# A change to a kernel

A Trainium2 kernel in raw Bass. Each change is traced through the code before it is run; then its result is given, and at the end why.

## The inputs

The reference program's inputs, by name, type and shape:

~~~text
L0_attn_x: float32 [2, 2048, 256]
L0_attn_W_q: float32 [256, 256]
L0_attn_W_k: float32 [256, 256]
L0_attn_W_v: float32 [256, 256]
L0_attn_W_o: float32 [256, 256]
L0_ffn_w_router: float32 [256, 16]
L0_ffn_w_fc: float32 [16, 256, 128]
L0_ffn_w_gate: float32 [16, 256, 128]
L0_ffn_w_proj: float32 [16, 128, 256]
L0_c: float32 [2, 256]
L0_wmod: float32 [256, 1536]
L1_attn_Wq: float32 [256, 256]
L1_attn_Wk: float32 [256, 256]
L1_attn_Wv: float32 [256, 256]
L1_attn_Wo: float32 [256, 256]
L1_ffn_W_qkv: float32 [256, 768]
L1_ffn_b_qkv: float32 [768]
L1_ffn_W_gate: float32 [256, 8]
L1_ffn_b_gate: float32 [8]
L1_ffn_W_experts: float32 [8, 256, 256]
L1_ffn_b_experts: float32 [8, 256]
L1_c: float32 [2, 256]
L1_wmod: float32 [256, 1536]
~~~

## The kernel

This version passes the check below. Parts that the changes do not touch are left out, as marked.

~~~python
from collections import namedtuple
from contextlib import ExitStack
import numpy as np
import concourse.bass as bass
from concourse import mybir
ALU = mybir.AluOpType
ACT = mybir.ActivationFunctionType
AX = mybir.AxisListType
F32 = mybir.dt.float32
BF16 = mybir.dt.bfloat16
F32R = mybir.dt.float32r
I32 = mybir.dt.int32
U32 = mybir.dt.uint32
ds = bass.ds
P = 128
B, T, D = 2, 2048, 256
# ... lines 17 to 19 left out
G = 512
TPG = G // P
GPB = T // G
KH = D // P
# ... lines 24 to 31 left out
XROWS = SHIFT0 + LOROWS
HROWS = 64
# ... lines 34 to 36 left out
E1 = 8
# ... lines 38 to 63 left out
def load_and_modulate(nc, m, io):
    with ExitStack() as ctx:
        sb, pb, sem = allocators(ctx, nc, "mod")
# ... lines 67 to 81 left out
        def _(sp):
            sp.dma_start(cT[:], io.c_t).then_inc(c_loaded, 16)
            sp.dma_start(wmod[:, 0], io.wmod[:, 0]).then_inc(w_loaded, 16)
            sp.dma_start(wmod[:, 1], io.wmod[:, 1]).then_inc(w_loaded, 16)
            xt = io.x.rearrange("(t p) d -> p t d", p=P)
            sp.dma_start(m.ident[:], io.ident).then_inc(consts_loaded, 16)
            sp.dma_start(m.triu[:], io.triu).then_inc(consts_loaded, 16)
            sp.dma_start(m.iota[:], io.iota).then_inc(consts_loaded, 16)
            for b in range(B):
                sp.dma_start(m.x[:, b * TPB:(b + 1) * TPB], xt[:, b * TPB:(b + 1) * TPB]).then_inc(m.x_loaded[b], 16)
# ... lines 92 to 102 left out
        def _(pe):
# ... lines 104 to 106 left out
            for layer in range(2):
                for v, idx in enumerate((0, 1, 3, 4)):
# ... lines 109 to 116 left out
            for layer in range(2):
                for v, idx in enumerate((2, 5)):
# ... lines 119 to 159 left out
def ln_buffers(ctx, nc, tag, ring=1):
    sb, pb, sem = allocators(ctx, nc, tag)
    return named(
        stats=sb("ln_stats", [P, TPG, 6]), mv=sb("ln_mv", [P, TPG, 2]), std=sb("ln_std", [P, TPG]),
        rstd=sb("ln_rstd", [P, TPG]), z=sb("ln_z", [P, TPG, D]), hT=sb("ln_hT", [P, ring * KH, G]),
        zT=pb("ln_zT", [P, KH, G]),
        stats_done=sem("ln_stats_done"), var_ready=sem("ln_var_ready"), std_ready=sem("ln_std_ready"),
        rstd_ready=sem("ln_rstd_ready"), z_ready=sem("ln_z_ready"), zT_ready=sem("ln_zT_ready"),
        h_ready=sem("ln_h_ready"))
def ln_stats(nc, dve, m, ln, n, tile):
    settle(dve, m)
    for t in range(TPG):
        nc.vector.bn_stats(ln.stats[:, t], m.x[:, ds(tile + t, 1)].rearrange("p a d -> p (a d)")).then_inc(ln.stats_done, 1)
# ... lines 173 to 176 left out
def ln_normalize(nc, dve, m, ln, n, tile, z_free):
# ... lines 178 to 182 left out
    for t in range(TPG):
        nc.vector.tensor_scalar(ln.z[:, t], m.x[:, ds(tile + t, 1)].rearrange("p a d -> p (a d)"),
                                ln.mv[:, t, 0:1], ln.rstd[:, t:t + 1], ALU.subtract, ALU.mult).then_inc(ln.z_ready, 1)
def ln_tensor(nc, pe, m, ln, n):
    pe.wait_ge(ln.h_ready, n * KH)
    for t in range(TPG):
        pe.wait_ge(ln.z_ready, n * TPG + t + 1)
        for half in range(KH):
# ... lines 191 to 195 left out
def ln_shift(nc, act, m, ln, n, b, layer, which, h_free=lambda: None, slot=0):
    act.wait_ge(ln.zT_ready, n + 1)
    h_free()
    for half in range(KH):
        shift = m.modv[:, layer, 2 * which, half, ds(b, 1)]
        scale = m.modv[:, layer, 2 * which + 1, half, ds(b, 1)]
        dst = ln.hT[:, ds(slot * KH + half, 1)].rearrange("p a n -> p (a n)")
        nc.scalar.activation(dst, ln.zT[:, half], ACT.Identity, bias=shift, scale=scale).then_inc(ln.h_ready, 1)
def split_buffers(ctx, nc, tag):
    sb, pb, sem = allocators(ctx, nc, tag)
    return named(
        whole=sb("sp_whole", [P, 4, G]), parts=sb("sp_parts", [P, 4, NPART, G], F32R),
        whole_ready=sem("sp_whole_ready"), hi_ready=sem("sp_hi_ready"),
        lo_ready=sem("sp_lo_ready"), stored=sem("sp_stored"))
def split_scalar_hi(nc, act, sp, n, a):
    act.wait_ge(sp.whole_ready, n * 4 + a + 1)
    act.wait_ge(sp.stored, n * (16 * 4 * NPART))
    nc.scalar.activation(sp.parts[:, a, 0], sp.whole[:, a], ACT.Copy).then_inc(sp.hi_ready, 1)
def split_vector_lo(nc, dve, sp, n, a):
    dve.wait_ge(sp.hi_ready, n * 4 + a + 1)
    nc.vector.tensor_tensor(sp.parts[:, a, 1], sp.whole[:, a], sp.parts[:, a, 0].bitcast(F32), ALU.subtract).then_inc(sp.lo_ready, 1)
def split_store(sync, io, sp, n, b, q, paired):
    for a in range(4):
        sync.wait_ge(sp.lo_ready, n * 4 + a + 1)
        r = a % 2
        for part, (dram, row0) in enumerate((((io.q_hi, 0), (io.q_lo, NSHIFT)), ((io.k_hi, 0), (io.k_lo, 0)))[a // 2]):
            rows = dram[ds(b, 1)].rearrange("a h c t -> (a h) c t")[:, row0:row0 + HD, ds(q * G, G)]
# ... lines 223 to 226 left out
            sync.dma_start(dst, sp.parts[:, a, part].bitcast(F32)).then_inc(sp.stored, 16)
def store_values(sync, io, va, v_copied, v_stored, n, b, q):
    sync.wait_ge(v_copied, n * 2 + 2)
    for g in range(NHG):
        dst = io.v_rows[ds(b, 1), g].rearrange("a p t n -> (a p) t n")[:, ds(q * TPG, TPG)]
        sync.dma_start(dst, va[:, :, g * VROW:(g + 1) * VROW]).then_inc(v_stored, 16)
def project_layer0(nc, m, io):
    with ExitStack() as ctx:
        sb, pb, sem = allocators(ctx, nc, "qkv0")
        ln, sp = ln_buffers(ctx, nc, "qkv0", ring=2), split_buffers(ctx, nc, "qkv0")
# ... lines 237 to 239 left out
        prod = sb("prod", [P, 4, G])
        va = sb("va", [P, TPG, NH * AUG])
        qk_ps = pb("qk_ps", [P, 4, G])
        v_ps = pb("v_ps", [P, TPG, D])
        loaded, ones_set = sem("loaded"), sem("ones_set")
# ... lines 245 to 248 left out
        def _(sync):
            sync.dma_start(w_qk[:], io.l0_wqk).then_inc(loaded, 16)
            sync.dma_start(w_v[:], io.l0_wv).then_inc(loaded, 16)
            sync.dma_start(cos[:], io.cos).then_inc(loaded, 16)
            sync.dma_start(sin[:], io.sin).then_inc(loaded, 16)
            with sync.Fori(0, B) as b:
                with sync.Fori(0, GPB) as q:
                    n = group_of(b, q)
                    store_values(sync, io, va, v_copied, v_stored, n, b, q)
                    split_store(sync, io, sp, n, b, q, paired=True)
            sync.wait_ge(v_stored, B * GPB * 16 * NHG)
            sync.wait_ge(sp.stored, B * GPB * 16 * 4 * NPART)
# ... lines 261 to 264 left out
        def _(dve):
# ... lines 266 to 268 left out
            dve.wait_ge(loaded, 64)
            dve.wait_ge(m.x_loaded[1], 16)
            with dve.Fori(0, B) as b:
                with dve.Fori(0, GPB) as q:
# ... lines 273 to 276 left out
                    c, s = cos[:, ds(q * G, G)], sin[:, ds(q * G, G)]
                    for a in range(2):
                        dve.wait_ge(qk_ready, n * 4 + 2 * a + 2)
                        dve.wait_ge(sp.whole_ready, n * 4 + 2 * a)
                        for r, (src, by) in enumerate(((0, c), (1, s), (0, s), (1, c))):
                            nc.vector.tensor_tensor(prod[:, r], qk_ps[:, 2 * a + src], by, ALU.mult).then_inc(prod_ready, 1)
                        dve.wait_ge(prod_ready, n * 8 + 4 * a + 4)
                        dve.wait_ge(sp.lo_ready, n * 4)
                        nc.vector.tensor_tensor(sp.whole[:, 2 * a], prod[:, 0], prod[:, 1], ALU.subtract).then_inc(sp.whole_ready, 1)
                        nc.vector.tensor_tensor(sp.whole[:, 2 * a + 1], prod[:, 2], prod[:, 3], ALU.add).then_inc(sp.whole_ready, 1)
                    for a in range(4):
                        split_vector_lo(nc, dve, sp, n, a)
        @block.scalar
        def _(act):
# ... lines 291 to 293 left out
            with act.Fori(0, B) as b:
                with act.Fori(0, GPB) as q:
# ... lines 296 to 298 left out
                    for a in range(2):
                        split_scalar_hi(nc, act, sp, n, a)
                    ln_shift(nc, act, m, ln, n + 1, b_next, 0, 0, lambda: act.wait_ge(v_ready, n * 2), (n + 1) % 2)
                    act.wait_ge(v_stored, n * (16 * NHG))
                    for pair in range(2):
                        act.wait_ge(v_ready, n * 2 + pair + 1)
                        dst = va[:, 2 * pair:2 * pair + 2].rearrange("p t (h c) -> p t h c", c=AUG)[:, :, :, 0:HD]
                        src = v_ps[:, 2 * pair:2 * pair + 2].rearrange("p t (h c) -> p t h c", c=HD)
                        nc.scalar.activation(dst, src, ACT.Copy).then_inc(v_copied, 1)
                    for a in range(2, 4):
                        split_scalar_hi(nc, act, sp, n, a)
        @block.tensor
        def _(pe):
            ln_tensor(nc, pe, m, ln, 0)
            pe.wait_ge(loaded, 64)
            with pe.Fori(0, B * GPB // 2) as i:
                for slot in range(2):
                    n = 2 * i + slot
                    h = ln.hT[:, slot * KH:(slot + 1) * KH]
                    pe.wait_ge(ln.h_ready, n * KH + KH)
                    pe.wait_ge(prod_ready, n * 8)
                    for a in range(4):
                        for kh in range(KH):
                            last = nc.tensor.matmul(qk_ps[:, a], w_qk[:, kh, a * P:(a + 1) * P], h[:, kh],
# ... lines 323 to 335 left out
LEAD = 8
# ... lines 337 to 341 left out
def softmax_attention(nc, m, io, tag, zero_slots=False):
    with ExitStack() as ctx:
        sb, pb, sem = allocators(ctx, nc, tag)
        QR = 4
        q_sb = sb("q_sb", [P, QR, PAIRS, G], F32R)
# ... lines 347 to 349 left out
        probs = sb("probs", [P, 2, HG, G])
# ... lines 351 to 354 left out
        o_sb = sb("o_sb", [P, G])
        inv = sb("inv", [P, TPG, HG])
        s_ps = pb("s_ps", [P, SB, G])
        max_ps = pb("max_ps", [P, 2, 2, G])
        o_ps = pb("o_ps", [P, G])
# ... lines 360 to 385 left out
        def load_q(eng, it, j):
            for half in range(2):
                row = half * HROWS
                for row0, rows, dram in ((0, HD, q_hi), (HD, HD, q_hi), (SHIFT0, LOROWS, q_lo)):
                    src = dram[ds(it, 1), j // GPB, half].rearrange("a c p t -> (a c) p t")
                    eng.dma_start(q_raw[row + row0:row + row0 + rows, j % QR],
                                  src[:, :, (j % GPB) * G:(j % GPB + 1) * G]).then_inc(q_loaded[j % QR], 16)
        def load_k(eng, it, g):
            for half in range(2):
                row = half * HROWS
                for row0, dram in ((0, k_hi), (HD, k_lo), (SHIFT0 + NSHIFT, k_hi)):
                    src = dram[ds(it, 1), g, half].rearrange("a c p t -> (a c) p t")
                    eng.dma_start(k_raw[row + row0:row + row0 + HD, g % 2], src).then_inc(k_loaded[g % 2], 16)
        def load_v(eng, it, g):
            eng.dma_start(v_sb[:, g % 2], vd[ds(it, 1), g].rearrange("a p t n -> (a p) t n")).then_inc(v_loaded[g % 2], 16)
        def store_shift(eng, n, j):
# ... lines 402 to 404 left out
            for part in range(NSHIFT):
                for half in range(2):
                    row = half * HROWS + SHIFT0 + part
                    dst = q_raw[row:row + 1, j % QR].rearrange("r p (t b i) -> r (p t) b i", b=P // CUTS, i=CUTS)
                    src = io.shift.rearrange("(b r h c) i -> r h c b i", r=NSHIFT, h=2, c=PAIRS * TPG)
                    eng.dma_start(dst, src[part:part + 1, half]).then_inc(shift_stored, 16)
# ... lines 411 to 437 left out
        def _(pool):
            for half in range(2):
                row = half * HROWS + SHIFT0
                nc.gpsimd.memset(k_raw[row:row + NSHIFT], -1.0).then_inc(rows_set, 1)
# ... lines 442 to 451 left out
        def _(pe):
            def maxima(used, r, j, k, it2):
# ... lines 454 to 460 left out
                pair, tile, part = k // (TPG * GPB), k // GPB % TPG, k % GPB
                for half in range(2):
                    rows = slice(half * HROWS, half * HROWS + XROWS)
                    last = nc.tensor.matmul(max_ps[:, r, half], q_sb[rows, j % QR, pair, tile * P:(tile + 1) * P],
                                            k_sb[rows, j // GPB % 2, pair, part * G:(part + 1) * G], start=True, stop=True)
# ... lines 466 to 469 left out
            def scores(n, j, u, h, first=False):
# ... lines 471 to 478 left out
                pair, rows = h // 2, slice(h % 2 * HROWS, h % 2 * HROWS + XROWS)
                nc.tensor.matmul(s_ps[:, (j * EXPS + u * HG + h) % SB], k_sb[rows, j // GPB % 2, pair, u * P:(u + 1) * P],
                                 q_sb[rows, j % QR, pair], start=True, stop=True).then_inc(s_ready, 1)
            def values(n, j, u, it, part):
                if part == 0:
# ... lines 484 to 489 left out
                cols = slice(part * (G // 2), (part + 1) * (G // 2))
                for h in range(HG):
                    last = nc.tensor.matmul(o_ps[32 * h:32 * h + AUG, cols], v_sb[:, j // GPB % 2, u, h * AUG:(h + 1) * AUG],
                                            probs[:, u % 2, h, cols], start=(u == 0 and part == 0), stop=(u == KT - 1),
                                            skip_group_check=True)
                if part == 1:
# ... lines 496 to 509 left out
            with pe.Fori(0, NIT) as it:
                for j in range(NB):
                    n = it * NB + j
                    for u in range(KT):
                        def ahead(i):
                            k, slot = 2 * (u + LEAD) + i, slot_of(j, u, i)
                            g = j + 1 + k // MAXI
                            return maxima(FIRST + it * SLOTS_IT + slot, slot % 2, g % NB, k % MAXI, it + g // NB)
# ... lines 518 to 522 left out
                        def values_behind(part):
                            if u > 0:
                                values(n, j, u - 1, it, part)
                            elif j > 0:
                                values(n - 1, j - 1, KT - 1, it, part)
# ... lines 528 to 538 left out
                        if u == RESULT_AT and j > 0:
                            slot = slot_of(j, u, 2)
                            turn_result(n - 1, FIRST + it * SLOTS_IT + slot, slot % 2)
                for part in range(2):
                    values(n, NB - 1, KT - 1, it, part)
                turn_result(n, FIRST + it * SLOTS_IT + SLOTS_IT - 1, (SLOTS_IT - 1) % 2)
        @block.scalar
        def _(act):
# ... lines 547 to 551 left out
            def copy_result(n, it, j):
                act.wait_ge(pv_done, (n + 1) * KT)
                act.wait_ge(slot_ready, result_ready(it, j))
                nc.scalar.activation(o_sb[:], o_ps[:], ACT.Copy).then_inc(o_copied, 1)
# ... lines 556 to 571 left out
        def _(dve):
# ... lines 573 to 575 left out
            def row_maxima(n, j, s, taken):
                if s == 0:
                    dve.wait_ge(slot_taken, taken)
                    for half in range(2):
                        parts = part_max[:, j % 2, :, half].rearrange("p (a c) -> p a c", c=GPB)
                        ins = nc.vector.reduce_max(row_max[:, half * PAIRS * TPG:(half + 1) * PAIRS * TPG], parts, AX.X)
# ... lines 582 to 585 left out
                elif s == 2:
                    dve.wait_ge(rowmax_step, n * 3 + 2)
                    nc.vector.tensor_tensor(max_parts[:, CUTS // 2:CUTS], row_max[:], max_parts[:, 0:CUTS // 2].bitcast(F32),
                                            ALU.subtract).then_inc(rowmax_step, 1)
# ... lines 590 to 594 left out
            def divide(n, it, j, used, r):
# ... lines 596 to 600 left out
                dst = m.att[:, ds(it, 1), (j % GPB) * TPG:(j % GPB + 1) * TPG, cols].rearrange("p a t (h c) -> p (a t) h c", h=HG)
# ... lines 602 to 608 left out
            with dve.Fori(0, NIT) as it:
                for j in range(NB):
                    n = it * NB + j
                    for u in range(KT):
                        for i in range(2):
                            k, slot = 2 * (u + LEAD) + i, slot_of(j, u, i)
                            max_take(FIRST + it * SLOTS_IT + slot, slot % 2, j + 1 + k // MAXI, k % MAXI)
                            if u >= KT - LEAD:
                                row_maxima(n + 1, j + 1, k % MAXI, slots_until(it, j, KT - LEAD - 1, 1))
                        if u == RESULT_AT and j > 0:
                            slot = slot_of(j, u, 2)
                            divide(n - 1, it, j - 1, FIRST + it * SLOTS_IT + slot, slot % 2)
                divide(n, it, NB - 1, FIRST + it * SLOTS_IT + SLOTS_IT - 1, (SLOTS_IT - 1) % 2)
            dve.wait_ge(slot_taken, FIRST + NIT * SLOTS_IT)
def wo_buffers(ctx, nc, tag, aT_ps=None, y_ps=None):
    sb, pb, sem = allocators(ctx, nc, tag)
    return named(
        a=sb("wo_a", [P, TPG, D]), aT=sb("wo_aT", [P, KH, G]), y=sb("wo_y", [P, TPG, D]), w=sb("wo_w", [P, KH, D]),
        aT_ps=pb("wo_aT_ps", [P, KH, G]) if aT_ps is None else aT_ps,
# ... lines 628 to 634 left out
        for half in range(KH):
# ... lines 636 to 641 left out
        for kh in range(KH):
# ... lines 643 to 646 left out
def wo_scalar(nc, act, wo, n):
    act.wait_ge(wo.a_turned, n + 1)
    act.wait_ge(wo.y_ready, n * 2)
    for half in range(KH):
        nc.scalar.activation(wo.aT[:, half], wo.aT_ps[:, half], ACT.Copy).then_inc(wo.aT_copied, 1)
def wo_vector(nc, dve, m, wo, n, b, layer):
    for pair in range(2):
        dve.wait_ge(wo.y_ready, n * 2 + pair + 1)
        gate = m.gates[:, layer, 0, ds(b, 1)].broadcast_to([P, 2, D])
        nc.vector.tensor_tensor(wo.y[:, 2 * pair:2 * pair + 2], wo.y_ps[:, 2 * pair:2 * pair + 2], gate, ALU.mult).then_inc(wo.y_scaled, 1)
    for pair in range(2):
        dve.wait_ge(wo.y_scaled, n * 2 + pair + 1)
        xs = m.x[:, ds(n * TPG + 2 * pair, 2)]
        nc.vector.tensor_tensor(xs, xs, wo.y[:, 2 * pair:2 * pair + 2], ALU.add).then_inc(wo.x_added, 1)
# ... lines 661 to 663 left out
    sb, pb, sem = allocators(ctx, nc, tag)
# ... lines 665 to 672 left out
def route_vector(nc, dve, m, rt, n, logits_ps, bias=None):
# ... lines 674 to 689 left out
    nc.vector.tensor_tensor(rt.logits[:], rt.p[:], wide(rt.mx[:]), ALU.subtract).then_inc(rt.shifted, 1)
# ... lines 691 to 712 left out
def finish_attention0_and_dispatch(nc, m, io):
    with ExitStack() as ctx:
        sb, pb, sem = allocators(ctx, nc, "post0")
        N, S = B * GPB, 2 * TPB
        w, w_gated, w_router = sb("w", [P, KH, D]), sb("w_gated", [P, B, KH, D]), sb("w_router", [P, KH, E0])
        aT, hT = sb("aT", [P, KH, G]), sb("hT", [P, 2, KH, G])
        stats, mv = sb("stats", [P, 2, TPG, 6]), sb("mv", [P, N, TPG, 2])
        std, rstd = sb("std", [P, N, TPG]), sb("rstd", [P, N, TPG])
        aT_ps, y_ps, zT_ps = pb("aT_ps", [P, KH, G]), pb("y_ps", [P, TPG, D]), pb("zT_ps", [P, KH, G])
# ... lines 722 to 728 left out
        before = [sb(f"before{i}", [P, S, E0]) for i in range(2)]
# ... lines 730 to 732 left out
        loaded, w_ready, ones_set = sem("loaded"), sem("w_ready"), sem("ones_set")
        a_turned, aT_copied, y_ready, x_added = sem("a_turned"), sem("aT_copied"), sem("y_ready"), sem("x_added")
        stats_done, var_ready, std_ready, rstd_ready = sem("stats_done"), sem("var_ready"), sem("std_ready"), sem("rstd_ready")
        z_ready, zT_ready, h_ready, logits_ready = sem("z_ready"), sem("zT_ready"), sem("h_ready"), sem("logits_ready")
# ... lines 737 to 740 left out
        def _(sync):
            sync.dma_start(w[:], io.l0_wo).then_inc(loaded, 16)
            sync.dma_start(w_router[:], io.w_router).then_inc(loaded, 16)
# ... lines 744 to 756 left out
        def _(pe):
# ... lines 758 to 773 left out
            def turn_normed(n):
                pe.wait_ge(h_ready, n * KH)
# ... lines 776 to 780 left out
            def route(n):
                pe.wait_ge(h_ready, n * KH + KH)
                for t in range(TPG):
                    for kh in range(KH):
                        last = nc.tensor.matmul(logits_ps[:, n // GPB, 0, n % GPB * TPG + t], hT[:, n % 2, kh, t * P:(t + 1) * P], w_router[:, kh],
# ... lines 786 to 795 left out
            pe.wait_ge(loaded, 32)
# ... lines 797 to 813 left out
        def _(act):
            def copy_turned(n):
                act.wait_ge(a_turned, n + 1)
                act.wait_ge(y_ready, n * 2)
                for half in range(KH):
                    nc.scalar.activation(aT[:, half], aT_ps[:, half], ACT.Copy).then_inc(aT_copied, 1)
# ... lines 820 to 822 left out
            def shift(n):
# ... lines 824 to 826 left out
                for half in range(KH):
                    nc.scalar.activation(hT[:, n % 2, half], zT_ps[:, half], ACT.Identity, bias=m.modv[:, 0, 2, half, n // GPB:n // GPB + 1],
                                         scale=m.modv[:, 0, 3, half, n // GPB:n // GPB + 1]).then_inc(h_ready, 1)
# ... lines 830 to 844 left out
        def _(dve):
# ... lines 846 to 851 left out
            def add(n):
                for pair in range(2):
                    dve.wait_ge(y_ready, n * 2 + pair + 1)
                    xs = m.x[:, n * TPG + 2 * pair:n * TPG + 2 * pair + 2]
                    nc.vector.tensor_tensor(xs, xs, y_ps[:, 2 * pair:2 * pair + 2], ALU.add).then_inc(x_added, 1)
# ... lines 857 to 864 left out
            def normalize(n):
# ... lines 866 to 868 left out
                for t in range(TPG):
                    nc.vector.tensor_scalar(m.z_all[:, n * TPG + t], m.x[:, n * TPG + t], mv[:, n, t, 0:1], rstd[:, n, t:t + 1],
                                            ALU.subtract, ALU.mult).then_inc(z_ready, 1)
            wide = lambda a: a.unsqueeze(2).broadcast_to([P, TPB, E0])
            def shift_logits(b):
# ... lines 874 to 876 left out
                nc.vector.tensor_tensor(logits[:], probs[:], wide(mx[:]), ALU.subtract).then_inc(shifted, 1)
# ... lines 878 to 917 left out
            dve.wait_ge(loaded, 32)
# ... lines 919 to 932 left out
def run_experts(nc, m, io):
    with ExitStack() as ctx:
        sb, pb, sem = allocators(ctx, nc, "moe")
        ET = B * CAP // P
        NSL = B * CAP
# ... lines 938 to 940 left out
        hT = sb("hT", [P, KH, NSL])
# ... lines 942 to 945 left out
        loaded = [sem(f"loaded{r}") for r in range(2)]
        stored = [sem(f"stored{r}") for r in range(2)]
        turned, h_ready, gf_ready, silu_ready, hid_ready = sem("turned"), sem("h_ready"), sem("gf_ready"), sem("silu_ready"), sem("hid_ready")
# ... lines 949 to 952 left out
        def _(sync):
            def load(e, r):
                sync.dma_start(rows[:, r], tiles(io.slot_rows)[ds(e, 1)].rearrange("a p t d -> (a p) t d")).then_inc(loaded[r], 16)
                sync.dma_start(w_gf[:, r], io.w_gate_fc[ds(e, 1)].rearrange("a p k n -> (a p) k n")).then_inc(loaded[r], 16)
                sync.dma_start(w_pr[:, r], io.w_proj[ds(e, 1)].rearrange("a p n -> (a p) n")).then_inc(loaded[r], 16)
# ... lines 958 to 964 left out
        def _(pool):
            with pool.Fori(0, E0 // 2) as i:
                for r in range(2):
                    e = i * 2 + r
                    pool.wait_ge(y_scaled, e * 2 + 2)
                    pool.dma_start(tiles(io.slot_out)[ds(e, 1)].rearrange("a p t d -> (a p) t d"), y[:, r]).then_inc(stored[r], 16)
# ... lines 971 to 973 left out
        def _(pe):
            def turn(e, i, r):
                pe.wait_ge(loaded[r], 48 * (i + 1))
                pe.wait_ge(h_ready, e * 2 * KH)
# ... lines 978 to 981 left out
            def expert(i, r, last_one=False):
                e = i * 2 + r
                pe.wait_ge(h_ready, (e + 1) * 2 * KH)
                pe.wait_ge(hid_ready, e)
                for v in range(2):
                    for kh in range(KH):
                        last = nc.tensor.matmul(gf_ps[:, v], w_gf[:, r, kh, v * HID:(v + 1) * HID], hT[:, kh],
# ... lines 989 to 1005 left out
        def _(act):
            def shift(e):
                act.wait_ge(turned, e + 1)
                act.wait_ge(gf_ready, e * 2)
                for half in range(KH):
                    for b in range(B):
                        cols = slice(b * CAP, (b + 1) * CAP)
                        nc.scalar.activation(hT[:, half, cols], rT_ps[:, half, cols], ACT.Identity,
                                             bias=m.modv[:, 0, 2, half, b:b + 1],
                                             scale=m.modv[:, 0, 3, half, b:b + 1]).then_inc(h_ready, 1)
# ... lines 1016 to 1038 left out
def linear_attention(nc, m, io):
    with ExitStack() as ctx:
        sb, pb, sem = allocators(ctx, nc, "lin")
        ln = ln_buffers(ctx, nc, "lin")
        HV = NHH * AUG
        HW = P // HG
        qk_ps = pb("qk_ps", [P, 4, G])
# ... lines 1046 to 1049 left out
        wo = wo_buffers(ctx, nc, "lin", qk_ps[:, 0:2], ln.zT[:].rearrange("p a n -> p (a n)").rearrange("p (t d) -> p t d", d=D))
        w_qk, w_v = sb("w_qk", [P, KH, 2 * D]), sb("w_v", [P, KH, D])
        head_of, parity = sb("head_of", [P, NHH]), sb("parity", [P, 2])
        qkT = sb("qkT", [P, 4, G])
        q_one = sb("q_one", [P, 2, 2, G])
# ... lines 1055 to 1064 left out
        loaded, ones_set = sem("loaded"), sem("ones_set")
# ... lines 1066 to 1074 left out
        def _(sync):
            sync.dma_start(w_qk[:], io.l1_wqk).then_inc(loaded, 16)
            sync.dma_start(w_v[:], io.l1_wv).then_inc(loaded, 16)
            sync.dma_start(head_of[:], io.head_of).then_inc(loaded, 16)
            sync.dma_start(parity[:], io.parity).then_inc(loaded, 16)
            sync.dma_start(wo.w[:], io.l1_wo).then_inc(loaded, 16)
# ... lines 1081 to 1094 left out
        def _(pe):
            def tokens_kv(n, t):
# ... lines 1097 to 1100 left out
                for kh in range(KH):
                    nc.tensor.matmul(kv_ps[:, 0:D], ln.hT[:, kh, tok], w_v[:, kh], start=(kh == 0), stop=(kh == KH - 1))
# ... lines 1103 to 1107 left out
            def scores(n, t):
# ... lines 1109 to 1114 left out
                for half in range(2):
                    for r in range(HG):
                        rows = slice(32 * r, 32 * r + 32)
                        last = nc.tensor.matmul(qk_ps[:, r, half * 2 * P:(half + 1) * 2 * P], qkT[rows, 2 + half, tok],
                                                q_one[rows, half, :, tok], start=True, stop=True, skip_group_check=True)
                last.then_inc(s_ready, 1)
            def values(c, t, part):
                pe.wait_ge(masked_ready, c * 2 + part + 1)
                for g in (part, 2 + part):
                    for h in range(HG):
                        hh = g * HG + h
                        last = nc.tensor.matmul(o_ps[HW * h:HW * h + AUG, g], va[:, t % 2, hh * AUG:(hh + 1) * AUG],
                                                masked[:, t % 2, 2 * part + h // 2, g // 2 * 2 + h % 2], start=False, stop=True,
# ... lines 1128 to 1135 left out
            def project(halves):
                for a in halves:
                    for kh in range(KH):
                        last = nc.tensor.matmul(qk_ps[:, a], w_qk[:, kh, a * P:(a + 1) * P], ln.hT[:, kh],
# ... lines 1140 to 1142 left out
            pe.wait_ge(loaded, 80)
            pe.wait_ge(ones_set, 1)
            pe.wait_ge(ln.h_ready, KH)
            project(K_HALVES)
            with pe.Fori(0, B) as b:
                with pe.Fori(0, GPB) as q:
# ... lines 1149 to 1191 left out
                    pe.wait_ge(ln.h_ready, (n + 2) * KH)
# ... lines 1193 to 1195 left out
        def _(act):
            def part_heads(n):
                for half in range(2):
                    act.wait_ge(qk_copied, n * 4 + 3 + half)
                    for one in range(2):
                        ins = nc.scalar.activation(q_one[:, half, one], qkT[:, half], ACT.Copy, scale=parity[:, one:one + 1])
                    ins.then_inc(one_ready, 1)
            def copy_sums(c):
                act.wait_ge(o_ready, c + 1)
                act.wait_ge(o_turned, c)
                nc.scalar.activation(o_sb[:], o_ps[:], ACT.Copy).then_inc(o_copied, 1)
            act.wait_ge(ones_set, 1)
            act.wait_ge(loaded, 80)
            ln_root(nc, act, m, ln, 0)
            ln_shift(nc, act, m, ln, 0, 0, 1, 0)
            with act.Fori(0, B) as b:
                with act.Fori(0, GPB) as q:
# ... lines 1213 to 1215 left out
                    for t in range(TPG):
                        c = n * TPG + t
                        act.wait_ge(kv_ready, c + 1)
                        nc.scalar.activation(va[:, t % 2].rearrange("p (h c) -> p h c", c=AUG)[:, :, 0:HD],
                                             kv_ps[:, 0:D].rearrange("p (h c) -> p h c", c=HD), ACT.Copy).then_inc(v_copied, 1)
                        nc.scalar.activation(k_tok[:, t % 2], kv_ps[:, D:2 * D], ACT.Copy).then_inc(k_copied, 1)
# ... lines 1222 to 1227 left out
        @block.vector
        def _(dve):
            def add_rows(n, b, tile, k):
                for t in range(TPG):
                    if k == 0:
                        dve.wait_ge(rows_in[t], 32 * (n + 1))
                    else:
                        dve.wait_ge(row_added, n * 2 * TPG + t + 1)
                    x = m.x[:, ds(tile + t, 1)].rearrange("p a d -> p (a d)")
                    p = m.top_p[:, ds(b, 1), k, ds(tile % TPB + t, 1)].rearrange("p a t -> p (a t)")
                    nc.vector.scalar_tensor_tensor(x, got[:, t, k], p, x, ALU.mult, ALU.add).then_inc(row_added, 1)
            def relu(halves, n, first):
                for i, a in enumerate(halves):
                    dve.wait_ge(qk_ready, n * 4 + first + i + 1)
                    nc.vector.tensor_scalar(qkT[:, a], qk_ps[:, a], 0.0, EPS_LIN, ALU.max, ALU.add).then_inc(qk_copied, 1)
            def divide(n, t):
                c = n * TPG + t
                heads = turn_ps.rearrange("p g (h c) -> p (g h) c", c=HW)
                dve.wait_ge(o_turned, c + 1)
                nc.vector.tensor_scalar(den[:], heads[:, :, HD], EPS_LIN, None, ALU.add).then_inc(den_step, 1)
                dve.wait_ge(den_step, c * 2 + 1)
                nc.vector.reciprocal(den[:], den[:]).then_inc(den_step, 1)
                dve.wait_ge(den_step, c * 2 + 2)
                if t == 0:
                    dve.wait_ge(wo.a_turned, n)
                nc.vector.tensor_tensor(wo.a[:, t].rearrange("p (h c) -> p h c", c=HD), heads[:, :, 0:HD],
                                        den[:].unsqueeze(2).broadcast_to([P, NH, HD]), ALU.mult).then_inc(wo.a_ready, 1)
            def group(b, q, last_one=False):
                n = group_of(b, q)
                b_next, tile = next_group(b, q)
                dve.wait_ge(o_ready, n * TPG)
                relu(Q_HALVES, n, 2)
                for t in range(TPG):
                    c = n * TPG + t
                    dve.wait_ge(s_ready, c + 1)
                    for part in range(2):
                        banks = slice(2 * part, 2 * part + 2)
                        nc.vector.tensor_tensor(masked[:, t % 2, banks].rearrange("p r e n -> p (r e) n"),
                                                qk_ps[:, banks].rearrange("p r (e n) -> p (r e) n", n=P),
                                                m.triu[:].unsqueeze(1).broadcast_to([P, NHH, P]), ALU.mult).then_inc(masked_ready, 1)
                    if t == TPG - 1:
                        ln_normalize(nc, dve, m, ln, n + 1, tile, lambda: None)
                    dve.wait_ge(st_ready, c + 1)
                    dve.wait_ge(st_added, b * (TPB + 1) + q * TPG + t + 1)
                    nc.vector.tensor_tensor(kv_new[:].rearrange("p a (h c) -> p a h c", c=AUG),
                                            st_ps.rearrange("p (a h c) -> p a h c", a=2, c=AUG),
                                            head_of[:].unsqueeze(1).unsqueeze(3).broadcast_to([P, 2, NHH, AUG]),
                                            ALU.mult).then_inc(st_masked, 1)
                    dve.wait_ge(st_masked, c + 1)
                    dve.wait_ge(state_read, c + 1)
                    state = kv_state[:, :, :, 0:AUG]
                    nc.vector.tensor_tensor(state, state, kv_new[:].rearrange("p a (h c) -> p a h c", c=AUG), ALU.add).then_inc(st_added, 1)
                    if t > 0:
                        divide(n, t - 1)
                    if t < 2 and not last_one:
                        add_rows(n + 1, b_next, tile, t)
                    if t == 2:
                        if not last_one:
                            dve.wait_ge(row_added, (n + 2) * 2 * TPG)
                        ln_stats(nc, dve, m, ln, n + 1, tile)
                divide(n, TPG - 1)
                relu(K_HALVES, n + 1, 0)
                wo_vector(nc, dve, m, wo, n, b, 1)
            for k in range(2):
                add_rows(0, 0, 0, k)
            dve.wait_ge(row_added, 2 * TPG)
            ln_stats(nc, dve, m, ln, 0, 0)
            ln_normalize(nc, dve, m, ln, 0, 0, lambda: None)
            dve.wait_ge(loaded, 80)
            relu(K_HALVES, 0, 0)
            for b in range(B):
                if b:
                    dve.wait_ge(o_ready, b * TPB)
                nc.vector.memset(kv_state[:], 0.0).then_inc(st_added, 1)
                with dve.Fori(0, GPB - (b == B - 1)) as q:
                    group(b, q)
            group(B - 1, GPB - 1, last_one=True)
def project_layer1_ffn(nc, m, io):
    with ExitStack() as ctx:
        sb, pb, sem = allocators(ctx, nc, "ffn1")
# ... lines 1308 to 1314 stand in the diff
        combT = sb("combT", [E1, TPG, P])
        acc = sb("acc", [P, TPG, D])
        acc_g = sb("acc_g", [P, TPG, D])
        qk_ps = pb("qk_ps", [P, 4, G])
        v_ps = pb("v_ps", [P, TPG, D])
        logits_ps = ln.zT[:, 0, 0:TPG * E1].rearrange("p (t e) -> p t e", e=E1)
        combT_ps = ln.zT[0:E1, 1].rearrange("p (t n) -> p t n", n=P)
        loaded, ones_set = sem("loaded"), sem("ones_set")
# ... lines 1323 to 1335 stand in the diff
                    store_values(sync, io, va, v_copied, v_stored, n, b, q)
                    split_store(sync, io, sp, n, b, q, paired=False)
            sync.wait_ge(v_stored, B * GPB * 16 * NHG)
            sync.wait_ge(sp.stored, B * GPB * 16 * 4 * NPART)
        @block.gpsimd
        def _(pool):
            nc.gpsimd.memset(va[:].rearrange("p t (h c) -> p (t h) c", c=AUG)[:, :, HD:AUG], 1.0).then_inc(ones_set, 1)
        @block.tensor
        def _(pe):
            ln_tensor(nc, pe, m, ln, 0)
            pe.wait_ge(loaded, 7 * 16)
            with pe.Fori(0, B * GPB // 2) as i:
                for slot in range(2):
                    n = 2 * i + slot
                    hT = ln.hT[:, slot * KH:(slot + 1) * KH]
                    pe.wait_ge(ln.h_ready, n * KH + KH)
                    for t in range(TPG):
                        for kh in range(KH):
                            last = nc.tensor.matmul(logits_ps[:, t], hT[:, kh, t * P:(t + 1) * P], w_gate[:, kh],
                                                    start=(kh == 0), stop=(kh == KH - 1))
                    last.then_inc(rt.logits_ready, 1)
                    pe.wait_ge(acc_step, n * TPG * NACC)
                    for a in range(4):
                        for kh in range(KH):
                            last = nc.tensor.matmul(qk_ps[:, a], w_qkv[:, kh, a * P:(a + 1) * P], hT[:, kh],
                                                    start=(kh == 0), stop=(kh == KH - 1))
                        last.then_inc(qk_ready, 1)
                    for t in range(TPG):
                        for kh in range(KH):
                            last = nc.tensor.matmul(v_ps[:, t], hT[:, kh, t * P:(t + 1) * P], w_qkv[:, kh, 2 * D:3 * D],
                                                    start=(kh == 0), stop=(kh == KH - 1))
                        if t % 2:
                            last.then_inc(v_ready, 1)
                    pe.wait_ge(comb_ready, n + 1)
                    for t in range(TPG):
                        last = nc.tensor.transpose(combT_ps[:, t], comb[:, t], m.ident[:])
                    last.then_inc(combT_ready, 1)
                    pe.wait_ge(combT_copied, n + 1)
                    pe.wait_ge(v_copied, n * 2 + 2)
# ... lines 1375 to 1380 stand in the diff
                        for pair in range(E1 // 2):
                            if t == 0:
                                pe.wait_ge(sp.whole_ready, n * 4 + pair + 1)
# ... lines 1384 to 1399 stand in the diff
                    b_next, _ = next_group(b, q)
                    route_scalar(nc, act, rt, n)
                    act.wait_ge(sp.lo_ready, n * 4)
                    for a in range(4):
                        act.wait_ge(qk_ready, n * 4 + a + 1)
                        nc.scalar.activation(sp.whole[:, a], qk_ps[:, a], ACT.Identity, bias=b_qk[:, a:a + 1]).then_inc(sp.whole_ready, 1)
                    for a in range(4):
                        split_scalar_hi(nc, act, sp, n, a)
                    act.wait_ge(combT_ready, n + 1)
                    act.wait_ge(bias_ready, n)
# ... lines 1410 to 1426 stand in the diff
                    dve.wait_ge(share_ready, n * 2 + 2)
                    nc.vector.tensor_tensor(comb[:], shares[:, 0], shares[:, 1], ALU.add).then_inc(comb_ready, 1)
                    dve.wait_ge(v_stored, n * (16 * NHG))
                    for pair in range(2):
                        dve.wait_ge(v_ready, n * 2 + pair + 1)
                        for t in (2 * pair, 2 * pair + 1):
                            ins = nc.vector.tensor_tensor(va[:, t].rearrange("p (h c) -> p h c", c=AUG)[:, :, 0:HD],
                                                          v_ps[:, t].rearrange("p (h c) -> p h c", c=HD),
                                                          b_v[:].rearrange("p (h c) -> p h c", c=HD), ALU.add)
                        ins.then_inc(v_copied, 1)
                    for a in range(4):
                        split_vector_lo(nc, dve, sp, n, a)
                    dve.wait_ge(comb_ready, n + 1)
                    dve.wait_ge(bias_ready, n + 1)
                    for t in range(TPG):
                        if t == 1:
                            ln_stats(nc, dve, m, ln, n + 1, tile)
                        if t == 2:
                            ln_normalize(nc, dve, m, ln, n + 1, tile, lambda: None)
                        s = (n * TPG + t) * NACC
                        nc.vector.tensor_copy(acc[:, t], v_ps[:, t]).then_inc(acc_step, 1)
                        for e in range(E1):
                            if e % 2 == 0:
                                dve.wait_ge(ex_ready, (n * TPG + t) * (E1 // 2) + e // 2 + 1)
                            dve.wait_ge(acc_step, s + 1 + e)
                            nc.vector.scalar_tensor_tensor(acc[:, t], qk_ps[:, e // 2, (e % 2) * D:(e % 2 + 1) * D], comb[:, t, e:e + 1],
                                                           acc[:, t], ALU.mult, ALU.add).then_inc(acc_step, 1)
                    dve.wait_ge(acc_step, (n + 1) * TPG * NACC)
                    gate = m.gates[:, 1, 1, ds(b, 1)].broadcast_to([P, TPG, D])
                    nc.vector.tensor_tensor(acc_g[:], acc[:], gate, ALU.mult).then_inc(gated, 1)
                    dve.wait_ge(gated, n + 1)
                    xs = m.x[:, ds(n * TPG, TPG)]
                    nc.vector.tensor_tensor(xs, xs, acc_g[:], ALU.add).then_inc(x_added, 1)
                    dve.wait_ge(x_added, n + 1)
def add_attention_and_store(nc, m, io):
    with ExitStack() as ctx:
        sb, pb, sem = allocators(ctx, nc, "end")
        scaled = sb("scaled", [P, 2, TPG, D])
        y_scaled, y_added, out_stored = sem("y_scaled"), sem("y_added"), sem("out_stored")
        out = io.out.rearrange("(t p) d -> p t d", p=P)
        block = ctx.enter_context(nc.Block())
        @block.vector
        def _(dve):
            for n in range(B * GPB):
                b, q = n // GPB, n % GPB
                if n >= 2:
                    dve.wait_ge(y_added, n - 1)
                gate = m.gates[:, 1, 1, b].unsqueeze(1).broadcast_to([P, TPG, D])
                nc.vector.tensor_tensor(scaled[:, n % 2], m.att[:, b, q * TPG:(q + 1) * TPG], gate, ALU.mult).then_inc(y_scaled, 1)
                dve.wait_ge(y_scaled, n + 1)
                xs = m.x[:, n * TPG:(n + 1) * TPG]
                nc.vector.tensor_tensor(xs, xs, scaled[:, n % 2], ALU.add).then_inc(y_added, 1)
        @block.sync
        def _(sync):
            for n in range(B * GPB):
                sync.wait_ge(y_added, n + 1)
                sync.dma_start(out[:, n * TPG:(n + 1) * TPG], m.x[:, n * TPG:(n + 1) * TPG]).then_inc(out_stored, 16)
            sync.wait_ge(out_stored, 16 * B * GPB)
class State:
    pass
def declare_state(nc, ctx):
    sb, _, sem = allocators(ctx, nc, "all")
    m = State()
    m.settled = sem("settled")
    m.x_loaded = [sem(f"x_loaded{b}") for b in range(B)]
    m.x = sb("x_res", [P, NT, D])
    m.ident, m.ident_b = sb("ident", [P, P]), sb("ident_b", [P, P], BF16)
    m.triu, m.triu_b = sb("triu", [P, P]), sb("triu_b", [P, P], BF16)
    m.iota, m.eps = sb("iota", [P, E0]), sb("eps", [P, 1])
    m.modv = sb("modv", [P, 2, 4, KH, B])
    m.gates = sb("gates", [P, 2, 2, B, D])
    m.top_p = sb("top_p", [P, B, 2, TPB])
    m.get_at = sb("get_at", [P, B, 2, TPB], I32)
    m.chosen = sb("chosen", [P, B, 2, TPB, E0], BF16)
    return m
def build_program(nc, tensors, out):
    dram = lambda name, shape, dt=F32: nc.dram_tensor(name, shape, dt).ap()
    io = named(out=out, **tensors,
               q_hi=dram("q_hi", [B, NH, HD, T]), q_lo=dram("q_lo", [B, NH, LOROWS, T]),
               k_hi=dram("k_hi", [B, NH, HD, T]), k_lo=dram("k_lo", [B, NH, HD, T]),
# ... lines 1507 to 1526 left out
def host_layout(inputs):
# ... lines 1528 to 1534 left out
    out = {
# ... lines 1536 to 1552 left out
        "b_gate1": np.broadcast_to(f("L1_ffn_b_gate"), (P, E1)),
        "w_exp": halves(f("L1_ffn_W_experts").transpose(1, 0, 2).reshape(D, E1 * D)),
        "b_exp": f("L1_ffn_b_experts"),
# ... lines 1556 to 1574 left out
~~~

## The check

Each version is built for the chip and then run in the instruction-level simulator with its race detector on. The run must end, and the outputs must be finite and agree with the reference within bounds. A version can fail by a data race, a semaphore race, a deadlock, NaN or inf, wrong values, a read of memory that it has not written, or a refusal by the build. The simulator fills memory that was never written with NaN and refuses most reads of bytes that still belong to an earlier tile.

## Change 1, to the kernel above

~~~diff
--- before.py
+++ after.py
@@ -1308,7 +1308,10 @@
         ln, sp, rt = ln_buffers(ctx, nc, "ffn1", ring=2), split_buffers(ctx, nc, "ffn1"), route_buffers(ctx, nc, "ffn1", E1)
         w_qkv, b_qk, b_v = sb("w_qkv", [P, KH, 3 * D]), sb("b_qk", [P, 4]), sb("b_v", [P, D])
         w_gate, b_gate = sb("w_gate", [P, KH, E1]), sb("b_gate", [P, E1])
-        w_exp, b_exp = sb("w_exp", [P, KH, E1 * D]), sb("b_exp", [E1, D])
+        w_hi, w_lo = sb("w_hi", [P, KH, E1 * D], F32R), sb("w_lo", [P, KH, E1 * D], F32R)
+        b_exp = sb("b_exp", [E1, D])
+        w_exp = sp.parts[:].bitcast(F32).rearrange("p a r n -> p (a r n)").rearrange("p (k n) -> p k n", k=KH)
+        h_hi, h_lo = sb("h_hi", [P, 2 * KH, G], F32R), sb("h_lo", [P, 2 * KH, G], F32R)
         va = sb("va", [P, TPG, NH * AUG])
         shares = sb("shares", [P, 2, TPG, E1])
         comb = sb("comb", [P, TPG, E1])
@@ -1323,13 +1326,15 @@
         qk_ready, v_ready, v_copied, v_stored = sem("qk_ready"), sem("v_ready"), sem("v_copied"), sem("v_stored")
         share_ready, comb_ready, combT_ready, combT_copied = sem("share_ready"), sem("comb_ready"), sem("combT_ready"), sem("combT_copied")
         bias_ready, ex_ready, acc_step, gated, x_added = sem("bias_ready"), sem("ex_ready"), sem("acc_step"), sem("gated"), sem("x_added")
+        w_hi_ready, w_lo_ready, h_hi_ready, h_lo_ready = sem("w_hi_ready"), sem("w_lo_ready"), sem("h_hi_ready"), sem("h_lo_ready")
         NACC = E1 + 1
         block = ctx.enter_context(nc.Block())
         @block.sync
         def _(sync):
             for dst, src in ((w_qkv, io.w_qkv), (b_qk, io.b_qk), (b_v, io.b_v), (w_gate, io.w_gate1), (b_gate, io.b_gate1),
-                             (w_exp, io.w_exp), (b_exp, io.b_exp)):
+                             (b_exp, io.b_exp)):
                 sync.dma_start(dst[:], src).then_inc(loaded, 16)
+            sync.dma_start(w_exp, io.w_exp).then_inc(loaded, 16)
             with sync.Fori(0, B) as b:
                 with sync.Fori(0, GPB) as q:
                     n = group_of(b, q)
@@ -1375,6 +1380,8 @@
                     for t in range(TPG):
                         last = nc.tensor.matmul(v_ps[:, t], combT[:, t], b_exp[:], start=True, stop=True)
                     last.then_inc(bias_ready, 1)
+                    pe.wait_ge(w_lo_ready, KH)
+                    pe.wait_ge(h_lo_ready, n * KH + KH)
                     for t in range(TPG):
                         if t == TPG - 1:
                             ln_tensor(nc, pe, m, ln, n + 1)
@@ -1384,16 +1391,26 @@
                             else:
                                 pe.wait_ge(acc_step, (n * TPG + t - 1) * NACC + 1 + 2 * pair + 2)
                             for kh in range(KH):
-                                last = nc.tensor.matmul(qk_ps[:, pair], hT[:, kh, t * P:(t + 1) * P],
-                                                        w_exp[:, kh, pair * 2 * D:(pair + 1) * 2 * D],
-                                                        start=(kh == 0), stop=(kh == KH - 1))
+                                for i, (h, w) in enumerate(((h_hi, w_hi), (h_hi, w_lo), (h_lo, w_hi))):
+                                    last = nc.tensor.matmul(qk_ps[:, pair], h[:, slot * KH + kh, t * P:(t + 1) * P],
+                                                            w[:, kh, pair * 2 * D:(pair + 1) * 2 * D],
+                                                            start=(kh == 0 and i == 0), stop=(kh == KH - 1 and i == 2))
                             last.then_inc(ex_ready, 1)
         @block.scalar
         def _(act):
+            def high_parts(n, slot):
+                for half in range(KH):
+                    act.wait_ge(ln.h_ready, n * KH + half + 1)
+                    nc.scalar.activation(h_hi[:, ds(slot * KH + half, 1)].rearrange("p a n -> p (a n)"),
+                                         ln.hT[:, ds(slot * KH + half, 1)].rearrange("p a n -> p (a n)"), ACT.Copy).then_inc(h_hi_ready, 1)
             act.wait_ge(loaded, 7 * 16)
             act.wait_ge(ones_set, 1)
             ln_root(nc, act, m, ln, 0)
             ln_shift(nc, act, m, ln, 0, 0, 1, 1)
+            high_parts(0, 0)
+            for kh in range(KH):
+                nc.scalar.activation(w_hi[:, kh], w_exp[:, kh], ACT.Copy).then_inc(w_hi_ready, 1)
+            act.wait_ge(w_lo_ready, KH)
             with act.Fori(0, B) as b:
                 with act.Fori(0, GPB) as q:
                     n = group_of(b, q)
@@ -1410,17 +1427,27 @@
                     nc.scalar.activation(combT[:], combT_ps, ACT.Copy).then_inc(combT_copied, 1)
                     ln_root(nc, act, m, ln, n + 1)
                     ln_shift(nc, act, m, ln, n + 1, b_next, 1, 1, lambda: act.wait_ge(ex_ready, n * TPG * (E1 // 2)), (n + 1) % 2)
+                    high_parts(n + 1, (n + 1) % 2)
         @block.vector
         def _(dve):
+            def low_parts(n):
+                for half in range(KH):
+                    dve.wait_ge(h_hi_ready, n * KH + half + 1)
+                    row = n % 2 * KH + half
+                    nc.vector.tensor_tensor(h_lo[:, ds(row, 1)], ln.hT[:, ds(row, 1)], h_hi[:, ds(row, 1)].bitcast(F32), ALU.subtract).then_inc(h_lo_ready, 1)
             ln_stats(nc, dve, m, ln, 0, 0)
             ln_normalize(nc, dve, m, ln, 0, 0, lambda: None)
             dve.wait_ge(loaded, 7 * 16)
             dve.wait_ge(ones_set, 1)
+            for kh in range(KH):
+                dve.wait_ge(w_hi_ready, kh + 1)
+                nc.vector.tensor_tensor(w_lo[:, kh], w_exp[:, kh], w_hi[:, kh].bitcast(F32), ALU.subtract).then_inc(w_lo_ready, 1)
             with dve.Fori(0, B) as b:
                 with dve.Fori(0, GPB) as q:
                     n = group_of(b, q)
                     _, tile = next_group(b, q)
                     route_vector(nc, dve, m, rt, n, logits_ps, b_gate[:])
+                    low_parts(n)
                     for k in range(2):
                         nc.vector.tensor_tensor(shares[:, k], rt.hot[:, k],
                                                 rt.top[:, :, k:k + 1].broadcast_to([P, TPG, E1]), ALU.mult).then_inc(share_ready, 1)
~~~

### Trace

1. The diff, hunk by hunk.
- Hunk 1: `w_exp` stops being its own tile and becomes an F32 view of `sp.parts`. New F32R tiles are `w_hi`, `w_lo` [P, 2, 2048] and `h_hi`, `h_lo` [P, 4, 512].
- Hunk 2: four new semaphores. The `w_exp` DMA moves after the loop; `loaded` still gets 7 increments of 16.
- Hunk 3: PE waits on `w_lo_ready`, `h_lo_ready` after the bias matmuls.
- Hunk 4: each expert matmul becomes three F32R matmuls into `qk_ps[:, pair]`. ACT gains `high_parts`, the `w_hi` copies and a wait on `w_lo_ready`.
- Hunk 5: ACT calls `high_parts(n + 1, ...)`. DVE gains the `w_lo` subtractions and `low_parts(n)`.

2. Shape of the view. `sp.parts` is [P, 4, NPART, G]. The split writes parts 0 and 1 and `split_store` walks two parts, which fits NPART = 2, giving 4·2·512 = 4096 elements. `w_exp` needs KH·E1·D = 2·8·256 = 4096. The rearrange gives [P, 2, 2048], matching the old tile. `loaded` reaches 6·16 + 16 = 112 = `7 * 16`.

3. Dtype of the DMA. The Trainium skill, DMA: Bandwidth & Descriptors, states that a float32r destination always casts and a cast needs the GpSimd queue. The access pattern here is `bitcast(F32)`, so source and destination are both F32 and the SP queue needs no cast. The readers `w_exp[:, kh]` on ACT and DVE also read as F32; no matmul reads this view.

4. Can the split overwrite `sp.parts` while the weights are still read? Readers are the two ACT copies and the two DVE subtractions.
- First writer: `split_scalar_hi` at n = 0, on ACT, after `act.wait_ge(w_lo_ready, KH)`. Each `w_lo` op waited `w_hi_ready >= kh + 1`, so `w_lo_ready = 2` covers all four readers.
- Second writer: `split_vector_lo` writes `sp.parts[:, a, 1]` after `sp.hi_ready >= a + 1`, which ACT raises only after that same wait.
- The DMA write is covered by `loaded >= 112` on ACT and DVE. `split_store` waits `sp.lo_ready`.
The alias is closed by `act.wait_ge(w_lo_ready, KH)`.

5. Prologue deadlock? DVE runs `ln_stats`, `ln_normalize`, then waits `w_hi_ready`. ACT runs `ln_root(0)`, `ln_shift(0)` (needs `zT_ready >= 1` from PE's `ln_tensor(0)`, which needs only `z_ready`), `high_parts(0, 0)`, the `w_hi` copies, and only then waits `w_lo_ready`. Each wait is met by work issued earlier on the other engine; no cycle.

6. Counts. `h_ready` gains 2 per `ln_shift`; `high_parts(n)` waits 2n+1, 2n+2, which orders the same-engine read of `ln.hT` after its write. `h_hi_ready`: n = 0 gives 2; `low_parts(0)` waits 1, 2; `low_parts(3)` waits 7, 8, from `high_parts(3)` at the end of ACT's trip 2; `low_parts(7)` waits 15, 16. The extra `high_parts(8, 0)` raises it to 18 with no waiter. PE waits `h_lo_ready >= 2, 8, 16` for n = 0, 3, 7; DVE gives exactly 2 per trip. Each semaphore has one incrementing engine.

7. Loop deadlock? `low_parts(n)` needs the end of ACT's trip n−1. That trip's `ln_shift(n)` needs `zT_ready >= n + 1` (PE trip n−1, t = 3) and `ex_ready >= 16(n − 1)`, neither depending on DVE trip n. PE's wait on `h_lo_ready` in trip n follows `comb_ready >= n + 1`, which DVE raises after `low_parts(n)`, so it adds no stall.

8. Overwrite of `h_hi` slot (n+1)%2, last used by group n−1. `high_parts(n + 1)` follows `ln_shift(n + 1)`, which waits `ex_ready >= 16n`. PE gives 4·4 = 16 per group, each on the last matmul; the Trainium skill, TensorE: Matmul & The Clock Gate, states that matmuls complete in program order. For n = 1, 16 covers all of group 0's reads of slot 0. DVE's read in `low_parts(n − 1)` is covered too, since those matmuls followed `h_lo_ready >= 2n`. For n = 0 slot 1 is fresh; for n = 7, 112 covers group 6.

9. Overwrite of `ln.hT` with the new DVE reader. `ln_shift(n + 1)` overwrites group n−1's slot; the same chain `h_lo_ready` → PE → `ex_ready >= 16n` orders it after `low_parts(n − 1)`. PE's remaining reads of `hT` (logits, qk, v of group n−1) precede those expert matmuls. DVE's read after the write follows through `h_hi_ready`, raised after ACT waited on `h_ready`.

10. Overwrite of `h_lo` rows n%2·2 + half by `low_parts(n)`, last read by PE in group n−2. DVE in trip n−2 waited `ex_ready >= (4(n−2) + 3)·4 + 4 = 16(n − 1)`: for n = 2, 16; for n = 7, 96. Those waits precede the write on DVE. Rows agree across engines: PE's `slot` is n % 2, as n = 2i + slot.

11. First reads. `w_hi` reaches PE via `w_hi_ready` → DVE → `w_lo_ready >= 2`; `h_hi` via `h_lo_ready`. All four F32R tiles are written by ACT or DVE with F32R outputs, in full, before PE reads them.

12. PSUM group. `qk_ps[:, pair]` is 512 fp32, one bank. Six matmuls: `start` at kh = 0, i = 0, `stop` at kh = 1, i = 2. The Trainium skill, PSUM — Partial Sum Buffer, gives a limit of 512 columns and `first_mm` on the first only; both hold. Stationary 128×128 and moving 128×512 are both F32R, output on all 128 partitions from partition 0. `ex_ready` stays on the last matmul. The bank waits on `whole_ready` and `acc_step` are unchanged.

13. Values. The sum is hi·hi + hi·lo + lo·hi; only lo·lo is dropped, a product of two rounding residues, second order in the F32R rounding error.

14. Space per partition. Growth: 16 + 16 − 16 + 8 + 8 = 32 KiB. This phase: `ln` about 12, `sp` 24, `w_qkv` 6, `w_hi`/`w_lo` 32, `h_hi`/`h_lo` 16, `acc`/`acc_g` 8, `va`, `combT`, biases under 12: about 110 KiB. Printed state: `x_res` 32 tiles × 1 KiB = 32, `gates` 8, small tiles about 4. Total about 155 KiB against about 208. The lines that allocate `m.att` and `m.z_all` are left out, so the full total cannot be formed; the printed part leaves about 50 KiB.

15. Weighing. No cycle, count mismatch or unordered pair was found. The riskiest new access is the reuse of `sp.parts` as the weight staging area, closed by `act.wait_ge(w_lo_ready, KH)` and carried to DVE by `sp.hi_ready`. The residual risk is a build refusal over unseen allocations or the F32 DMA into an F32R tile. The forecast is a pass.

Verdict before the run: it passes the check (chance of passing: 77 in 100).

### Result

The version deadlocked.

~~~text
DeadlockException: Deadlock detected!
simulate(): machine quiescent with 42 timeline(s) still parked — deadlock:
  core 0 I-21825: parked on SemWait { wait: SyncWait { sync_type: semaphore, id: 123, ant_name: Some("ffn1_ln_h_ready"), wait_mode: sem_ge_imm, wait_value: Some(12), wait_reg: None }, receive_overhead_ns: 29 }
  core 0 I-22023: parked on SemWait { wait: SyncWait { sync_type: semaphore, id: 129, ant_name: Some("ffn1_rt_shifted"), wait_mode: sem_ge_reg, wait_value: None, wait_reg: Some("Activation_tmp_22020") }, receive_overhead_ns: 8 }
[cut]
~~~

## Trying a fix

The first parked wait is on `ffn1_ln_h_ready` for an immediate 12, although a count taken from a `Fori` variable would sit in a register. On PE, `n = 2 * i + slot` uses the loop's `i`, but hunk 4 adds `for i, (h, w) in enumerate(...)`, which rebinds that Python name while slot 0 is traced and leaves it at 2. Slot 1 is then traced with n = 2·2 + 1 = 5, so its first wait is 5·2 + 2 = 12. In the first pass `h_ready` gets only 2 + 2 = 4. PE stops before the logits of group 1, and the second line, `ffn1_rt_shifted`, is likely ACT in `route_scalar` waiting for DVE, which lacks those logits. The inner index needs its own name; that mends every count of slot 1. No other printed line of the change rebinds a loop variable.

~~~diff
--- before.py
+++ after.py
@@ -1392,8 +1392,8 @@
                                 pe.wait_ge(acc_step, (n * TPG + t - 1) * NACC + 1 + 2 * pair + 2)
                             for kh in range(KH):
-                                for i, (h, w) in enumerate(((h_hi, w_hi), (h_hi, w_lo), (h_lo, w_hi))):
+                                for term, (h, w) in enumerate(((h_hi, w_hi), (h_hi, w_lo), (h_lo, w_hi))):
                                     last = nc.tensor.matmul(qk_ps[:, pair], h[:, slot * KH + kh, t * P:(t + 1) * P],
                                                             w[:, kh, pair * 2 * D:(pair + 1) * 2 * D],
-                                                            start=(kh == 0 and i == 0), stop=(kh == KH - 1 and i == 2))
+                                                            start=(kh == 0 and term == 0), stop=(kh == KH - 1 and term == 2))
                             last.then_inc(ex_ready, 1)
         @block.scalar
~~~

With `term` as the inner index, `i` stays the loop's register in slot 1, so its waits become 4i + 4 on `h_ready` and follow the pass. The start and stop flags keep their meaning, and no space or semaphore is added. The remaining risk is what the stop in the first pass hid: a race on the `h_hi`, `h_lo` or `sp.parts` reuse, or the accuracy of the three-term product. The printed waits order those reuses, so a pass is likely. Chance of passing: 92 in 100.

The patched version passed the check.

The run confirms that renaming the index ends the deadlock, and that no fault hid behind it in the simulator; the patched version was not run on a chip. The patch cures the fault, adds no wait and gives up nothing of the change. The reading of the `ffn1_rt_shifted` line rests on left-out routing lines and stays likely. No run tested a hunk of the change alone.

## Why change 1 failed

The rule comes from the code: `for slot in range(2):` is unrolled at build time, so `n = 2 * i + slot` for slot 1 needs `i` still to be the counter that `as i` bound. Before the change nothing in that body rebound `i`. The built program itself carries the unsatisfiable constant wait, so a chip would hang too (not run).

The trace in hindsight. Step 12 had the line in hand: "`start` at kh = 0, i = 0, `stop` at kh = 1, i = 2". It read `i` as a fresh name without checking it against the enclosing `as i`. Step 10 quoted "n = 2i + slot" and assumed that `i` was still the loop counter when slot 1 is built.

Step 6 is false for odd groups: "PE waits `h_lo_ready >= 2, 8, 16` for n = 0, 3, 7". In slot 1 that wait is the constant 12. Step 12's "The bank waits on `whole_ready` and `acc_step` are unchanged" holds for the lines only: in slot 1 the `whole_ready` waits become the constants 21 to 24. Step 7 and step 15's "No cycle, count mismatch" fall with it. Step 4 holds in both versions, since it rests on no wait of PE. The ordering arguments of steps 8 and 9 use the `h_lo_ready` wait of every group, so they describe the patched version only, which passed in the simulator.

To carry over. When a change binds a Python name inside a loop that is unrolled at build time, as a new inner loop does, check that name against every name that code traced later still reads, the counters of the enclosing loops among them. Then recompute indices such as `n = 2 * i + slot` for the second unrolled copy.
